# A change to a kernel

A Trainium2 kernel in raw Bass. Each change is traced through the code before it is run; then its result is given, and at the end why.

## The inputs

From the reference program:

~~~python
kernel_name = 'mk_seq_postln_d1_jaxref_r4_17ef04'
~~~

The reference program's inputs, by name, type and shape:

~~~text
L0_attn_x: float32 [32, 512, 256]
L0_attn_Wk: float32 [256, 256]
L0_attn_Wv: float32 [256, 256]
L0_attn_Wr: float32 [256, 256]
L0_attn_Wo: float32 [256, 256]
L0_attn_spatial_decay: float32 [256]
L0_attn_spatial_first: float32 [256]
L0_attn_mix_k: float32 [256]
L0_attn_mix_v: float32 [256]
L0_attn_mix_r: float32 [256]
L0_ffn_attention_mask: float32 [4, 1, 1024, 1024]
L0_ffn_position_ids: int32 [4, 1024]
L0_ffn_router_w: float32 [256, 1]
L0_ffn_router_b: float32 [1]
L0_ffn_wq: float32 [256, 256]
L0_ffn_wk: float32 [256, 256]
L0_ffn_wv: float32 [256, 256]
L0_ffn_wo: float32 [256, 256]
L0_ffn_w1: float32 [256, 1024]
L0_ffn_w2: float32 [1024, 256]
L0_ffn_ln1: float32 [256]
L0_ffn_ln2: float32 [256]
~~~

## The kernel

This version passes the check below. Parts that the changes do not touch are left out, as marked.

~~~python
import concourse.bass as bass
from concourse import mybir
from contextlib import ExitStack
import numpy as np
def rwkv_then_selected_block_kernel(nc, x_chan, w_attn, columns, mask_rows, positions,
                                    router_w, router_b, w_qk, w_v, w_o, w_up, w_down,
                                    out):
    fp32 = mybir.dt.float32
    i32 = mybir.dt.int32
    u32 = mybir.dt.uint32
    ALU = mybir.AluOpType
    ACT = mybir.ActivationFunctionType
    AX = mybir.AxisListType
    P = 128
    B, C, T = x_chan.shape
    CC = C // P
    TJ = T // P
    HALF = C // 4
    EPS = 1e-5
# ... lines 20 to 24 left out
    NP = B // 2
    H, HD = 16, 16
    F = w_up.shape[1]
    FC = F // P
    GP = 2
    NG = NP // GP
    SEQS = ((0, 16), (16, 28), (28, 32))
    SA = 16
    S = 1024
# ... lines 34 to 41 left out
    with ctx:
        def sb(name, shape, dt=fp32):
            return ctx.enter_context(nc.sbuf_tensor(name, shape, dt))
        def sem(name):
            return ctx.enter_context(nc.semaphore(name))
# ... lines 47 to 60 left out
        mhalf = sb("mhalf", [P, 2 * TJ])
# ... lines 62 to 72 left out
        top = [0]
        def place(*shape):
# ... lines 75 to 77 left out
            a = arena[:, top[0]:top[0] + n]
            top[0] += n
            assert top[0] <= ARENA, top[0]
            if len(shape) == 2:
                a = a.rearrange("p (a b) -> p a b", b=shape[1])
            elif len(shape) == 3:
                a = a.rearrange("p (a b c) -> p a b c", b=shape[1], c=shape[2])
            return a
        def both(*shape):
            return [place(*shape), place(*shape)]
        xt = [place(TJ, C) for _ in range(RING)]
        st6 = both(TJ, 6)
        stat = both(TJ, 7)
        nm = both(TJ)
        xc = [place(CC, T) for _ in range(RING)]
        MIXED = top[0]
        xm = both(3, T)
        ek = place(CC, T)
        er = both(CC, T)
        aa = place(CC, T)
        bb = place(CC, T)
        num = both(CC, T)
        den = both(CC, T)
        ld = both(CC, T)
        gg = both(CC, T)
        LAST = 5 * T
        assert top[0] <= ARENA - LAST
        top[0] = ARENA - LAST
# ... lines 106 to 112 left out
        ps = ctx.enter_context(nc.psum_tensor("ps", [P, 8, 512], fp32))
# ... lines 114 to 120 left out
        def half_at(at, a, b):
            return halves[:, at:at + a * b].rearrange("p (a b) -> p a b", b=b)
        wup_hi, wup_lo = half_at(0, CC, F), half_at(CC * F, CC, F)
        wdn_hi, wdn_lo = half_at(2 * CC * F, FC, C), half_at(2 * CC * F + FC * C, FC, C)
# ... lines 125 to 131 stand in the diff
        wseq = [sb("wseq0", [B, T]), sb("wseq1", [B, T])]
        topv = sb("topv", [B, K])
        ties = sb("ties", [B, K])
# ... lines 135 to 148 left out
        sel = sb("sel", [P, 2, NP])
        rowf = sb("rowf", [P, 2, NP])
        row_i = sb("row_i", [P, NP], i32)
        msk_i = sb("msk_i", [P, NP], i32)
# ... lines 153 to 161 left out
        fst = sb("fst", [P, 2, GP, 10])
        dtick = sb("dtick", [P, 1])
        top[0] = 0
        h2T = place(CC, NP * P)
        x1 = place(NP, C)
        top[0] = MIXED
        hn = both(C)
        hnT = both(CC, P)
        rq = both(2 * C)
        rtmp = place(2 * C)
        qT = both(CC, P)
# ... lines 173 to 198 stand in the diff
            return wa[:, q, :, :].rearrange("p c o -> p (c o)") if q < 3 else mask_ring[q % 3]
        def xsel(q):
            return kept[:, q, :] if q < 4 else x_later[:, q - 4, :]
        def xsel_group(g):
            return kept[:, GP * g:GP * (g + 1), :] if GP * g < 4 else x_later[:, GP * g - 4:GP * (g + 1) - 4, :]
# ... lines 204 to 260 left out
        idx_ready = sem("idx_ready")
# ... lines 262 to 284 left out
        qT_done = sem("qT_done")
        kblk_done = sem("kblk_done")
# ... lines 287 to 292 left out
        pT_done = sem("pT_done")
# ... lines 294 to 299 left out
        x1_done = sem("x1_done")
        w_staged = sem("w_staged")
        w_split = sem("w_split")
        w_rounded = sem("w_rounded")
        h2_rounded = sem("h2_rounded")
        h2_split = sem("h2_split")
        u_rounded = sem("u_rounded")
        u_split = sem("u_split")
# ... lines 308 to 310 left out
        hn2_made = sem("hn2_made")
        hn2_turned = sem("hn2_turned")
        h2T_done = sem("h2T_done")
# ... lines 314 to 322 stand in the diff
        x2_pow_done = sem("x2_pow_done")
        outr_ready = sem("outr_ready")
        scattered = sem("scattered")
        rows_in = [sem(f"rows_in{k}") for k in range(8)]
        mrow_in = [sem(f"mrow_in{k}") for k in range(3)]
        chan_v = x_chan.rearrange("b (c p) t -> b p c t", p=P)
        out_v = out.rearrange("b (j p) c -> b p j c", p=P)
# ... lines 330 to 335 stand in the diff
        block = ctx.enter_context(nc.Block())
        DEPTH = 3
        LOOPED = 4
        def periods(eng, period):
            for k in range(RING):
                period(At(0, k))
            with eng.Fori(1, LOOPED) as i:
                for k in range(RING):
                    period(At(i, k))
        def last_periods(period, first=LOOPED * RING, past=B + DEPTH):
            for n in range(first, past):
                period(At(n // RING, n % RING))
# ... lines 348 to 354 left out
        def tables_of(first):
            return 2 if 2 * first + 1 < MB else 1
        def pair(n):
            return At(n // RING, n % RING)
        class At:
            def __init__(self, i, k, ring=RING):
                self.i, self.k, self.ring = i + k // ring, k % ring, ring
                self.n = self.i * ring + self.k
                self.par, self.turn = self.k % 2, self.i * (ring // 2) + self.k // 2
            def back(self, d):
                return At(self.i, self.k - d, self.ring)
            def exists(self):
                return not isinstance(self.n, int) or 0 <= self.n < B
            def below(self, count):
                return not isinstance(self.n, int) or self.n < count
            def is_pair(self, back):
                return not isinstance(self.n, int) or 0 <= self.n - back < NP
            def had(self, d):
                return not isinstance(self.n, int) or self.n >= d
        def by_twos(eng, count, step):
            for n in range(count):
                step(At(n // 2, n % 2, 2))
        @block.sync
        def _(sp):
            sp.dma_start(cols[:, :], columns).then_inc(small_in, 16)
            sp.dma_start(rwb[:, :], router_w.rearrange("(a c) -> a c", a=1).to_broadcast([P, C])).then_inc(small_in, 16)
            sp.dma_start(rbb[:, :], router_b.rearrange("(a c) -> a c", a=1).to_broadcast([P, 1])).then_inc(small_in, 16)
# ... lines 382 to 414 left out
            sp.wait_ge(w_split, 4)
            sp.dma_start(w_stage.rearrange("p (c o) -> p c o", o=C), w_down.rearrange("(c p) o -> p c o", p=P)).then_inc(w_staged, 16)
        @block.gpsimd
        def _(pool):
# ... lines 419 to 423 left out
            g.memset(mhalf[:, :], -0.5).then_inc(consts_made, 1)
# ... lines 425 to 442 left out
            def differences_of(s):
                pool.wait_ge(chan_in[s.k], 48 * (s.i + 1))
                pool.wait_ge(scaled, s.n)
                g.tensor_tensor(diff[:, :], xc[s.k][:, 0, :], xs[s.k][:, :], ALU.subtract).then_inc(diff_made, 1)
# ... lines 447 to 451 left out
            def log_sum_of(s):
                pool.wait_ge(ld_done, s.n + 1)
                pool.wait_ge(ls_done, s.n + 1)
                g.tensor_tensor(ld[s.par][:, :, :], ld[s.par][:, :, :], er[s.par][:, :, :], ALU.add).then_inc(sum_done, 1)
            def gate_of(s):
# ... lines 457 to 460 left out
                g.tensor_tensor(gg[s.par][:, :, :], num[s.par][:, :, :], ld[s.par][:, :, :], ALU.mult).then_inc(g_ready, 1)
            def scale_of(s):
# ... lines 463 to 465 left out
                g.tensor_tensor(stat[s.par][:, :, S1:S2 + 1], stat[s.par][:, :, VE:VN + 1], mhalf[:, 0:2 * TJ].rearrange("p (j a) -> p j a", a=2), ALU.pow).then_inc(s2_done, 1)
                pool.wait_ge(s2_done, s.n + 1)
                g.tensor_tensor(nm[s.par][:, :], stat[s.par][:, :, MEAN], stat[s.par][:, :, S2], ALU.mult).then_inc(nm_done, 1)
                g.tensor_copy(stats_all[:, s.n, :, :], stat[s.par][:, :, :]).then_inc(stats_kept, 1)
            pool.wait_ge(mixed, 1)
            def gather_rows(q, batch):
                pool.wait_ge(idx_ready, batch)
                past = SEQS[group_of(q)][1]
                for k in range(RING):
                    pool.wait_ge(row_out[k], 16 * len(range(k, past, RING)))
                g.indirect_dma_start(xsel(q), None, out_rows[0:past * T, :],
                                     bass.IndirectOffsetOnAxis(ap=row_i[:, q:q + 1], axis=0)).then_inc(rows_in[q % 8], 16)
            def gather_mask(q):
                if q >= 6:
                    pool.wait_ge(mt_turned, q - 2)
                g.indirect_dma_start(mrow(q), None, mask_rows,
                                     bass.IndirectOffsetOnAxis(ap=msk_i[:, q:q + 1], axis=0)).then_inc(mrow_in[q % 3], 16)
            def normed(q):
                pool.wait_ge(rows_in[q % 8], 16 * (q // 8 + 1))
                if q >= 2:
                    pool.wait_ge(hn_turned, q - 1)
                g.tensor_scalar(hn[q % 2], xsel(q), slotval[:, q, 2:3], None, ALU.mult).then_inc(hn_made, 1)
            def x_of(q):
                pool.wait_ge(hn_made, q + 1)
                g.tensor_scalar(xsel(q), xsel(q), slotval[:, q, 0:1], None, ALU.mult).then_inc(x_made, 1)
# ... lines 491 to 497 left out
            def normed2(q):
# ... lines 499 to 501 left out
                g.tensor_scalar(hn2[q % 2], x1[:, q, :], norm2[q % 2][:, 2:3], None, ALU.mult).then_inc(hn2_made, 1)
            def value_tiles_cleared():
# ... lines 504 to 508 left out
                for k in range(RING):
                    g.tensor_copy(vblk[k].rearrange("p b (n d) -> p (b n) d", d=34)[:, :, 32:34], hind[:, :].unsqueeze(1).to_broadcast([P, H, 2])).then_inc(zeros_made, 1)
            def split_weight(n):
                hi, lo = ((wup_hi, wup_lo), (wdn_hi, wdn_lo))[n // 4]
                part = slice(512 * (n % 4), 512 * (n % 4 + 1))
                pool.wait_ge(w_rounded, n // 2 + 1)
                g.tensor_tensor(lo.rearrange("p c o -> p (c o)")[:, part], w_stage[:, part], hi.rearrange("p c o -> p (c o)")[:, part].bitcast(fp32),
                                ALU.subtract).then_inc(w_split, 1)
            def period(at):
                nxt = at.back(-1)
# ... lines 519 to 522 left out
                if at.had(1) and at.back(1).exists():
                    gate_of(at.back(1))
                if nxt.exists():
                    mixes_of(nxt)
                if at.had(2) and at.back(2).exists():
                    scale_of(at.back(2))
# ... lines 529 to 534 left out
                if at.n == 29:
                    for q in range(0, 3):
                        gather_rows(q, 1)
                if at.n == 30:
                    gather_rows(3, 2)
            def attention_begun():
                pool.wait_ge(r_ready, B - 1)
                for q in range(2):
                    normed(q)
                    x_of(q)
                pool.wait_ge(k_ready, B)
                gather_mask(0)
            periods(pool, period)
            last_periods(period, past=B)
            pool.wait_ge(r_ready, B)
            gather_mask(1)
            gate_of(At(0, B - 1))
            gather_mask(2)
# ... lines 553 to 555 left out
                    g.memset(pr[par][:, :, KC:K], 0.0).then_inc(zeros_made, 1)
            for q in range(NP + 4):
                if 4 <= q:
# ... lines 559 to 564 stand in the diff
                if q == 1:
                    scale_of(At(0, B - 1))
                    gather_rows(4, 2)
                    gather_rows(5, 2)
                if q == 3:
                    gather_rows(6, 3)
                    gather_rows(7, 3)
                if q == 5:
                    for late in range(8, 11):
                        gather_rows(late, 4)
# ... lines 575 to 604 stand in the diff
            mm = nc.tensor.matmul
            def keep_warm(bank, count):
                for _ in range(count):
                    mm(ps[:, bank, 0:P], ident[:, :], ident[:, :], start=True, stop=True)
            def projections(s):
                pe.wait_ge(mixed, s.n + 1)
                for m, bank, ready, used in ((0, psK, k_ready, den_done), (1, psV, v_ready, num_done), (2, psR, r_ready, clamp_done)):
# ... lines 612 to 615 left out
                    for o in range(CC):
                        for c in range(CC):
                            rhs = xm[s.par][:, m, :] if c == 0 else xc[s.k][:, c, :]
                            last = mm(bank[:, o, :], wa[:, m, c, o * P:(o + 1) * P], rhs, start=(c == 0), stop=(c == CC - 1))
                    last.then_inc(ready, 1)
            def outputs(s):
# ... lines 622 to 625 left out
                for j in range(TJ):
                    tokens = slice(j * P, (j + 1) * P)
                    for c in range(CC):
                        mm(psY[:, j, c * P:(c + 1) * P], xc[s.k][:, c, tokens], ident[:, :], is_transpose=True, start=(c == 0), stop=False)
                    for c in range(CC):
                        last = mm(psY[:, j, :], gg[s.par][:, c, tokens], wa[:, 3, c, :], start=False, stop=(c == CC - 1))
                last.then_inc(y_ready, 1)
            def period(at):
                if at.exists():
                    projections(at)
                if at.had(1) and at.back(1).exists():
                    outputs(at.back(1))
                if isinstance(at.n, int):
                    selection(at.n)
            def weights_turn(group):
                s0, past = SEQS[group]
                ns = past - s0
                pe.wait_ge(w_ready, group + 1)
                for j in range(TJ):
                    if group == 2:
                        last = mm(ps[32 * j:32 * j + ns, 6, 384:512], weights[:, j, s0:past], ident[:, :], start=True, stop=True)
                    else:
                        last = nc.tensor.transpose(ps[0:ns, 4 + group, j * P:(j + 1) * P], weights[:, j, s0:past], ident[:, :])
                last.then_inc(w_turned, 1)
            def slots_turn(group, bank, col):
                ns = SEQS[group][1] - SEQS[group][0]
                pe.wait_ge(slots_ready, group + 1)
                for j in range(TJ):
                    nc.tensor.transpose(ps[:, bank, col + j * ns:col + (j + 1) * ns], wseq[0][0:ns, j * P:(j + 1) * P], ident[0:ns, 0:ns])
                for h in range(2):
                    last = mm(ps[h * K:(h + 1) * K, bank, col + TJ * ns:col + TJ * ns + ns // 2], thr_rows[0:ns, :], ident[0:ns, h:ns:2], start=True, stop=True)
                last.then_inc(slots_turned, 1)
            def picks(first, past, bank, col):
                pe.wait_ge(oh_made, past)
# ... lines 660 to 737 left out
            def o_turn(at):
                pe.wait_ge(o_done, at.n + 1)
                selection_b_read(at.n + 3)
                if at.had(1):
                    pe.wait_ge(x1_done, at.n)
# ... lines 743 to 745 left out
            def hn_turn(at):
# ... lines 747 to 749 left out
                if at.had(2):
                    pe.wait_ge(qT_done, at.n - 1)
                    pe.wait_ge(kblk_done, at.n - 1)
# ... lines 753 to 755 left out
            def scores(at):
                pe.wait_ge(qT_done, at.n + 1)
                pe.wait_ge(kblk_done, at.n + 1)
                if at.had(1):
                    pe.wait_ge(pT_done, at.n)
# ... lines 761 to 775 left out
            def values(at, v_before):
                pe.wait_ge(pT_done, at.n + 1)
# ... lines 778 to 783 left out
            def project_o(at):
                pe.wait_ge(oT_done, at.n + 1)
                selection_b(at.n + 3)
                for c in range(CC):
                    last = mm(ps[:, 6, 0:C], oT[at.par][:, c, :], wo[:, c, :], start=(c == 0), stop=(c == CC - 1))
                last.then_inc(o_projected, 1)
            def hn2_turn(at, q_before):
                pe.wait_ge(hn2_made, at.n + 1)
                pe.wait_ge(rope_done, q_before)
                for c in range(CC):
                    last = nc.tensor.transpose(ps[:, 7, c * P:(c + 1) * P], hn2[at.par][:, c * P:(c + 1) * P], ident[:, :])
# ... lines 795 to 823 left out
            def att_period(n):
                at = pair(n)
                if n + 1 < NP:
                    hn_turn(pair(n + 1))
                    mask_turn(pair(n + 1))
                if n < NP:
                    project_qk(at)
                if 2 <= n < NP + 2:
                    p_turn(pair(n - 2))
                if n < NP:
# ... lines 834 to 841 stand in the diff
                    qk_turn(at, min(n + 2, NP))
                if n + 1 < NP:
                    mask_pick(pair(n + 1))
                if 4 <= n:
                    hn2_turn(pair(n - 4), min(n + 1, NP))
                if 2 <= n < NP + 2:
# ... lines 848 to 855 stand in the diff
            pe.wait_ge(clamp_done, B)
            pe.wait_ge(den_done, B)
            hn_turn(pair(0))
# ... lines 859 to 861 left out
            hn_turn(pair(1))
            mask_pick(pair(0))
            outputs(At(0, B - 1))
# ... lines 865 to 875 stand in the diff
                        chunk = slice((2 * k + h) * P, (2 * k + h + 1) * P)
                        for c in range(CC):
                            for t, (w, x) in enumerate(((wup_hi, h2_hi), (wup_hi, h2_lo), (wup_lo, h2_hi))):
                                last = mm(ps[:, k, h * GP * P:(h + 1) * GP * P], w[:, c, chunk], x[g.par][:, c, :],
                                          start=(c == 0 and t == 0), stop=(c == CC - 1 and t == 2))
# ... lines 881 to 900 stand in the diff
            a = nc.scalar
            act.wait_ge(ang_ready, 1)
            a.activation(trt, trn, ACT.Sin).then_inc(sin_done, 1)
# ... lines 904 to 939 left out
            def variances_of(s):
                act.wait_ge(aggr_done, s.n + 1)
                a.activation(stat[s.par][:, :, VE], stat[s.par][:, :, VAR], ACT.Copy, bias=EPS)
                a.activation(stat[s.par][:, :, VN], stat[s.par][:, :, VAR], ACT.Copy, scale=1.0 + EPS / 4, bias=EPS * EPS / 4)
                a.activation(stat[s.par][:, :, MEAN], stat[s.par][:, :, MEAN], ACT.Copy, scale=-1.0).then_inc(t2_done, 1)
# ... lines 945 to 950 left out
            def rms_of(group):
                s0, s1 = SEQS[group]
                act.wait_ge(meansq_ready, group + 1)
                a.activation(meansq[:, s0:s1, :], meansq[:, s0:s1, :], ACT.Ln, bias=lnbias[:, 1:2]).then_inc(rms_ln, 1)
                act.wait_ge(rms_ln, group + 1)
# ... lines 956 to 985 left out
            def v_copy(at):
# ... lines 987 to 989 left out
                for b in range(2):
                    for h in range(2):
                        dst = vblk[at.k][h * K:(h + 1) * K, b, :].rearrange("p (n d) -> p n d", d=34)[:, :, h * HD:(h + 1) * HD]
                        src = ps[b * K:(b + 1) * K, 4, 0:C].rearrange("p (n d) -> p n d", d=2 * HD)[:, :, h * HD:(h + 1) * HD]
# ... lines 994 to 1002 left out
            def q_copy(at):
# ... lines 1004 to 1006 left out
                a.activation(qT[at.par].rearrange("p c k -> p (c k)"), ps[:, 5, 0:CC * P], ACT.Copy).then_inc(qT_done, 1)
            def k_copy(at):
# ... lines 1009 to 1011 left out
                last.then_inc(kblk_done, 1)
            def pT_copy(at):
# ... lines 1014 to 1016 left out
                a.activation(pT[at.par].rearrange("p n k -> p (n k)"), ps[:, 0:2, :].rearrange("p b k -> p (b k)"), ACT.Copy).then_inc(pT_done, 1)
            def oT_copy(at):
                act.wait_ge(o_turned, at.n + 1)
                a.activation(oT[at.par].rearrange("p c k -> p (c k)"), ps[:, 6, 0:C], ACT.Copy).then_inc(oT_done, 1)
            def norm2_of(at):
                act.wait_ge(x1_done, at.n + 1)
                a.activation(squares, x1[:, at.n, :], ACT.Square, accum_out=norm2[at.par][:, 0:1]).then_inc(ssq2_done, 1)
                act.wait_ge(ssq2_done, at.n + 1)
                a.activation(norm2[at.par][:, 1:2], norm2[at.par][:, 0:1], ACT.Ln, scale=1.0 / C, bias=lnbias[:, 1:2]).then_inc(ln2_done, 1)
                act.wait_ge(ln2_done, at.n + 1)
                a.activation(norm2[at.par][:, 2:3], norm2[at.par][:, 1:2], ACT.Exp, scale=-0.5).then_inc(rstd2_done, 1)
            def weight_rounded(n):
                hi = (wup_hi, wdn_hi)[n // 2]
                part = slice(1024 * (n % 2), 1024 * (n % 2 + 1))
# ... lines 1031 to 1033 left out
                a.activation(hi.rearrange("p c o -> p (c o)")[:, part], w_stage[:, part], ACT.Copy).then_inc(w_rounded, 1)
            def mask_keep(at):
                act.wait_ge(mask_picked, at.n + 1)
                for b in range(2):
                    block = slice(b * K, (b + 1) * K)
                    last = a.activation(mall[block, at.n, :], ps[block, mask_bank(at.n), 384 + b * K:384 + (b + 1) * K], ACT.Copy)
                last.then_inc(mall_done, 1)
            def h2T_copy(at):
                act.wait_ge(hn2_turned, at.n + 1)
# ... lines 1043 to 1048 stand in the diff
                    hnT_copy(pair(n + 1))
                if n == 2:
                    rows_of(At(0, B - 1))
                if n == 4:
# ... lines 1053 to 1058 stand in the diff
                    v_copy(at)
                if n == 1:
                    variances_of(At(0, B - 1))
                    rows_of(At(0, B - 3))
                    rows_of(At(0, B - 2))
                if 3 <= n < NP + 3:
                    oT_copy(pair(n - 3))
                if n < NP:
                    q_copy(at)
                    k_copy(at)
                if 4 <= n:
                    act.wait_ge(hn2_turned, n - 3)
                if n + 1 < NP:
                    mask_keep(pair(n + 1))
                if 4 <= n:
                    h2T_copy(pair(n - 4))
                if 1 <= n < NP + 1:
                    exp_p(pair(n - 1))
                if n in (10, 11, 15, 16):
                    weight_rounded({10: 0, 11: 1, 15: 2, 16: 3}[n])
            periods(act, period)
            last_periods(period, past=B)
            act.wait_ge(bm_made, 1)
            act.wait_ge(zeros_made, 2 * RING)
# ... lines 1083 to 1107 stand in the diff
            for k in range(RING):
                v.memset(xs[k][0:HALF, 0:1], 0.0).then_inc(edges_zero, 1)
# ... lines 1110 to 1121 left out
            link(v.tensor_tensor(ang.rearrange("p (n d) -> p n d", d=HF), trt[:, 0, 0:MB * TJ].unsqueeze(2).to_broadcast([P, MB * TJ, HF]),
                                 inv[:, :].unsqueeze(1).to_broadcast([P, MB * TJ, HF]), ALU.mult))
            v.tensor_scalar(trn[:, 0, :], ang, TWO_PI_INV, 0.25, ALU.mult, ALU.add)
            link(v.tensor_scalar(trn[:, 1, :], ang, TWO_PI_INV, None, ALU.mult))
            link(v.tensor_scalar(trn, trn, MAGIC, MAGIC, ALU.add, ALU.subtract))
            twice = ang.unsqueeze(1).to_broadcast([P, 2, NT])
            link(v.scalar_tensor_tensor(trt, trn, -C1, twice, ALU.mult, ALU.add))
            link(v.scalar_tensor_tensor(trt, trn, -C2, trt, ALU.mult, ALU.add))
            link(v.scalar_tensor_tensor(trt, trn, -C3, trt, ALU.mult, ALU.add))
            link(v.tensor_scalar(trt[:, 0, :], trt[:, 0, :], HALF_PI, None, ALU.add))
# ... lines 1132 to 1134 left out
            v.tensor_tensor(diff[:, :], xc[0][:, 0, :], xs[0][:, :], ALU.subtract).then_inc(diff_made, 1)
            dve.wait_ge(diff_made, 1)
            for m, done in enumerate((None, scaled, mixed)):
                last = v.scalar_tensor_tensor(xm[0][:, m, :], diff[:, :], mix[:, m:m + 1], xs[0][:, :], ALU.mult, ALU.add)
# ... lines 1139 to 1147 left out
            v.tensor_scalar(hind[:, 0:1], pcol[:, 1:2], -1.0, 1.0, ALU.mult, ALU.add)
            v.tensor_copy(hind[:, 1:2], pcol[:, 1:2]).then_inc(which_half, 1)
            link(v.tensor_scalar(seq[:, :], seq[:, :], pcol[:, 1:2], None, ALU.add))
            v.tensor_scalar(rowb[:, :], seq[:, :], float(T), None, ALU.mult)
            v.tensor_scalar(mskb[:, :], seq[:, :], float(MB - 1), float(S // T * S), ALU.min, ALU.mult)
            v.tensor_scalar(slot_no[:, :], slot_no[:, :], float(KC), None, ALU.min)
            for j in range(TJ):
                last = v.tensor_scalar(tcol[:, j:j + 1], pcol[:, 0:1], float(j * P), None, ALU.add)
            link(last)
            v.tensor_copy(tokval[:, :, :, 3], tcol[:, :].unsqueeze(1).to_broadcast([P, B, TJ]))
# ... lines 1158 to 1165 left out
            for c in range(CC):
                v.tensor_scalar(ewb[:, c, :], ewb[:, c, :], euw[:, 1, c:c + 1], None, ALU.mult).then_inc(ewb_made, 1)
            v.bn_stats(rwst[:, 0:6], rwb[:, :]).then_inc(rw_chain, 1)
            dve.wait_ge(rw_chain, 1)
            v.bn_aggr(rwst[:, 6:8], rwst[:, 0:6]).then_inc(rw_chain, 1)
            dve.wait_ge(rw_chain, 2)
            v.tensor_scalar(rwb[:, :], rwb[:, :], rwst[:, 6:7], None, ALU.subtract).then_inc(rw_chain, 1)
# ... lines 1173 to 1182 left out
            def products_of(s):
                dve.wait_ge(v_ready, s.n + 1)
                dve.wait_ge(ek_done, s.n + 1)
                v.tensor_tensor(psV[:, :, :], ek[:, :, :], psV[:, :, :], ALU.mult).then_inc(ekv_done, 1)
# ... lines 1187 to 1198 left out
            def num_of(s):
                dve.wait_ge(ekv_done, s.n + 1)
                for c in range(CC):
                    v.tensor_tensor_scan(aa[:, c, 1:T], ewb[:, c, 0:T - 1], psV[:, c, 0:T - 1], 0.0, ALU.mult, ALU.add).then_inc(scan_a_done, 1)
# ... lines 1203 to 1241 left out
            def token_weights(g):
                group = slice(*SEQS[g])
# ... lines 1244 to 1249 left out
                v.tensor_scalar(w, w, rbb[:, 0:1], None, ALU.add).then_inc(w_ready, 1)
                v.tensor_tensor(meansq[:, group, :], meansq[:, group, :], sc1, ALU.mult).then_inc(meansq_ready, 1)
                link(v.tensor_tensor(tokval[:, group, :, 0], tokval[:, group, :, 0], sc1, ALU.mult))
                v.tensor_copy(tokval[:, group, :, 1], w)
            def token_halves(g):
                group = slice(*SEQS[g])
# ... lines 1256 to 1259 left out
                v.tensor_tensor(lo, tokval[:, group, :, :], hi.bitcast(fp32), ALU.subtract).then_inc(toks_split, 1)
# ... lines 1261 to 1274 left out
            def top_round(g, n):
                rows, eight = rows_in_use(g), slice(8 * n, 8 * n + 8)
                before = wsrc if n == 0 else wseq[(n - 1) % 2]
                link(v.max(topv[rows, eight], before[rows, :]))
                if n < K // 8 - 1:
                    link(v.match_replace(wseq[n % 2][rows, :], topv[rows, eight], before[rows, :], NEG))
            def slots_chosen(g, part):
# ... lines 1282 to 1291 left out
                else:
                    link(v.scalar_tensor_tensor(e, wsrc[rows, :], last, e, ALU.is_gt, ALU.add))
                    link(v.tensor_tensor_scan(c, one, e, 0.0, ALU.mult, ALU.add))
                    v.tensor_tensor(e, e, c, ALU.mult).then_inc(slots_ready, 1)
            def slots_copied_of(g, bank, col):
                s0, past = SEQS[g]
# ... lines 1298 to 1301 left out
                v.tensor_copy(thr[:, s0 // 2:past // 2], ps[:, bank, col + TJ * ns:col + TJ * ns + ns // 2]).then_inc(slots_copied, 1)
                dve.wait_ge(slots_copied, g + 1)
            def one_hot(q):
                b = 2 * q - SEQS[group_of(q)][0]
                v.tensor_tensor(oh[:, q, :, :].rearrange("p j (h k) -> p j h k", h=2),
                                slot_of[:, :, b:b + 2].unsqueeze(3).to_broadcast([P, TJ, 2, K]),
                                slot_no[:, :].unsqueeze(1).unsqueeze(1).to_broadcast([P, TJ, 2, K]), ALU.is_equal).then_inc(oh_made, 1)
# ... lines 1309 to 1327 left out
            def selection(n):
# ... lines 1329 to 1357 left out
                if n == 31:
                    top_round(1, 1)
            periods(dve, period)
            last_periods(period, past=B)
# ... lines 1362 to 1368 left out
            def softmax_in(at):
# ... lines 1370 to 1373 left out
                mask = mall[:, at.n, :].unsqueeze(1).unsqueeze(1).to_broadcast([P, 4, 4, K])
                raw = ps[:, 0:4, 0:256].rearrange("p t (h k) -> p t h k", k=K)
                v.tensor_tensor(raw, raw, mask, ALU.add).then_inc(s_done, 1)
# ... lines 1377 to 1379 left out
                v.tensor_tensor(sc.rearrange("p (t h) k -> p t h k", t=4)[:, :, :, 0:KC], raw[:, :, :, 0:KC],
                                mx[at.par].rearrange("p (t h) -> p t h", t=4).unsqueeze(3).to_broadcast([P, 4, 4, KC]),
                                ALU.subtract).then_inc(sub_done, 1)
            def rope(at):
# ... lines 1384 to 1391 left out
                cos = trg[:, 0, at.n, :].unsqueeze(1)
                sin = trg[:, 1, at.n, :].unsqueeze(1)
                v.tensor_tensor(dst, src, cos.unsqueeze(1).to_broadcast([P, 2 * H, 2, HF]), ALU.mult)
                for half in range(2):
                    last = v.tensor_tensor(tmp[:, :, half, :], src[:, :, 1 - half, :], sin.to_broadcast([P, 2 * H, HF]), ALU.mult)
                last.then_inc(rope_part, 1)
            def output_of(at):
# ... lines 1399 to 1404 left out
                v.tensor_tensor(osb[at.par].rearrange("p (n h d) -> p n h d", h=2, d=HD), o[:, :, 0:32].rearrange("p n (h d) -> p n h d", h=2),
                                rd[at.par].rearrange("p (n h) -> p n h", h=2).unsqueeze(3).to_broadcast([P, H // 2, 2, HD]),
                                ALU.mult).then_inc(o_done, 1)
            def residual(at):
                dve.wait_ge(o_projected, at.n + 1)
# ... lines 1410 to 1419 stand in the diff
                if n == 4:
                    slots_copied_of(1, 6, 256)
# ... lines 1422 to 1426 left out
                if n == 6:
                    top_round(2, 1)
                if n == 7:
                    keep_values(11, 14, 6, 256, 5)
                if n == 8:
                    top_round(2, 5)
                if n == 9:
                    top_round(2, 7)
# ... lines 1435 to 1439 left out
                    one_hot(15)
                if n == 12:
# ... lines 1442 to 1451 stand in the diff
                    top_round(2, 0)
                    token_halves(2)
# ... lines 1454 to 1456 left out
                if n == 6:
                    top_round(2, 2)
                if n == 7:
                    top_round(2, 3)
                    top_round(2, 4)
                if n == 8:
                    top_round(2, 6)
                if n == 9:
                    slots_chosen(2, 0)
                if n == 12:
# ... lines 1467 to 1472 stand in the diff
                    mask_copy(pair(n + 1))
                if n < NP:
                    rope(at)
                selection_early(n)
                if 1 <= n < NP + 1:
                    softmax_in(pair(n - 1))
                if 2 <= n < NP + 2:
                    output_of(pair(n - 2))
# ... lines 1481 to 1486 stand in the diff
            one_hot(7)
            top_round(1, 2)
            top_round(1, 3)
            mask_copy(pair(1))
# ... lines 1491 to 1509 stand in the diff
            def mlp_period(g):
# ... lines 1511 to 1545 stand in the diff
    import numpy as np
    import concourse.bacc as bacc
    from concourse import mybir as mb
# ... lines 1549 to 1551 left out
    arrays = {
        "x_chan": x.transpose(0, 2, 1),
        "w_attn": np.stack([np.asarray(inputs["L0_attn_" + n]).T for n in ("Wk", "Wv", "Wr", "Wo")]),
        "columns": np.concatenate(
            [np.asarray(inputs["L0_" + n]).reshape(-1, 128).T for n in ("attn_spatial_first", "attn_spatial_decay", "ffn_ln1", "ffn_ln2")]
            + [np.asarray(inputs["L0_attn_mix_" + n])[:128, None] for n in "kvr"], axis=1),
# ... lines 1558 to 1561 left out
        "w_qk": np.concatenate([inputs["L0_ffn_wq"], inputs["L0_ffn_wk"]], axis=1),
# ... lines 1563 to 1572 left out
~~~

## The check

Each version is built for the chip and then run in the instruction-level simulator with its race detector on. The run must end, and the outputs must be finite and agree with the reference within bounds. A version can fail by a data race, a semaphore race, a deadlock, NaN or inf, wrong values, a read of memory that it has not written, or a refusal by the build. The simulator fills memory that was never written with NaN and refuses most reads of bytes that still belong to an earlier tile.

## Change 1, to the kernel above

~~~diff
--- before.py
+++ after.py
@@ -125,7 +125,7 @@
         rest = 2 * CC * F + 2 * FC * C
         h2_hi, h2_lo = ([half_at(rest + (2 * n + i) * CC * GP * P, CC, GP * P) for i in range(2)] for n in range(2))
         rest += 4 * CC * GP * P
-        u_hi, u_lo = half_at(rest, FC, GP * P), half_at(rest + FC * GP * P, FC, GP * P)
+        u_halves = [[half_at(at + i * FC * GP * P, FC, GP * P) for i in range(2)] for at in (rest, 0)]
         psK, psV, psR = ps[:, 0:2, :], ps[:, 2:4, :], ps[:, 4:6, :]
         psY = ps[:, 6:8, :].rearrange("p a (j c) -> p (a j) c", c=C)
         wsrc = sb("wsrc", [B, T])
@@ -173,26 +173,27 @@
         mall = place(NP, K)
         mrt = place(TJ, P)
         x_later = place(NP - 4, C)
-        after_kept = top[0]
         mx = both(H)
         rd = both(H)
         squares = place(C)
         osb = both(C)
+        oT = both(CC, P)
+        hn2 = both(C)
+        after_small = top[0]
         kblk = [place(CC, 2 * P) for _ in range(2)]
         sc = ewb.rearrange("p a (h k) -> p (a h) k", k=K)
         pT = both(H // 2, P)
-        oT = both(CC, P)
-        hn2 = both(C)
         pr = both(H, K)
         mask_ring = [place(T) for _ in range(3)]
         VB = RING * H * 34
         assert top[0] <= ARENA - VB, top[0]
         top[0] = ARENA - VB
         vblk = [place(2, H // 2 * 34) for _ in range(RING)]
-        top[0] = after_kept
+        top[0] = after_small
         uT = both(FC, GP * P)
         x2 = both(GP, C)
         share = both(GP, C)
+        top[0] = MIXED
         outr = place(NP, C)
         w_stage = wa.rearrange("p a b c -> p (a b c)")
         def mrow(q):
@@ -314,9 +315,9 @@
         up_ready = sem("up_ready")
         gelu_done = sem("gelu_done")
         down_ready = sem("down_ready")
-        x2_done = sem("x2_done")
         x2_read = sem("x2_read")
         x2_weighted = sem("x2_weighted")
+        share_done = sem("share_done")
         x2_bn_done = sem("x2_bn_done")
         x2_aggr_done = sem("x2_aggr_done")
         x2_var_ready = sem("x2_var_ready")
@@ -330,6 +331,8 @@
         out_rows = out.rearrange("b t c -> (b t) c")
         def pair_at(g, i):
             return slice(GP * g.n + i, GP * g.n + i + 1) if isinstance(g.n, int) else bass.ds(g.n * GP + i, 1)
+        def u_of(g):
+            return u_halves[1 if g.n == NG - 1 else 0]
         def first_part_over(eng):
             for k in range(RING):
                 eng.wait_ge(row_out[k], 16 * (B // RING))
@@ -559,6 +562,12 @@
                     normed2(q - 4)
                 if q < NP:
                     rope_end(q)
+                if q == 12:
+                    for late in range(14, NP):
+                        gather_rows(late, 6)
+                if q + 2 < NP:
+                    normed(q + 2)
+                    x_of(q + 2)
                 if q == 0:
                     scale_of(At(0, B - 2))
                     scores_padded()
@@ -575,30 +584,28 @@
                 if q == 7:
                     for late in range(11, 14):
                         gather_rows(late, 5)
+                if q + 3 < 14:
+                    gather_mask(q + 3)
                 if q == 12:
                     for late in range(14, NP):
-                        gather_rows(late, 6)
-                    for late in range(14, NP):
                         gather_mask(late)
-                if q + 2 < NP:
-                    normed(q + 2)
-                    x_of(q + 2)
-                if q + 3 < 14:
-                    gather_mask(q + 3)
                 if q in (11, 12, 16, 17):
                     for n in range(2):
                         split_weight({11: 0, 12: 2, 16: 4, 17: 6}[q] + n)
-            def store_group(n):
-                pool.wait_ge(outr_ready, n + 1)
-                for q in range(GP * n, GP * (n + 1)):
-                    g.indirect_dma_start(out_rows, bass.IndirectOffsetOnAxis(ap=row_i[:, q:q + 1], axis=0),
-                                         outr[:, q, :], None).then_inc(scattered, 16)
-            for group in range(NG):
-                pool.wait_ge(x2_var_ready, group + 1)
-                g.tensor_tensor(fst[:, group % 2, :, 9], fst[:, group % 2, :, 8], mhalf[:, 0:GP], ALU.pow).then_inc(x2_pow_done, 1)
-                if group >= 1:
-                    store_group(group - 1)
-            store_group(NG - 1)
+            def store(q):
+                pool.wait_ge(outr_ready, q + 1)
+                g.indirect_dma_start(out_rows, bass.IndirectOffsetOnAxis(ap=row_i[:, q:q + 1], axis=0),
+                                     outr[:, q, :], None).then_inc(scattered, 16)
+            for group in range(NG - 1):
+                pool.wait_ge(x2_var_ready, GP * (group + 1))
+                g.tensor_tensor(fst[:, group % 2, :, 9], fst[:, group % 2, :, 8], mhalf[:, 0:GP], ALU.pow).then_inc(x2_pow_done, GP)
+                for q in range(GP * group, GP * group + GP):
+                    store(q)
+            for i in range(GP):
+                q = NP - GP + i
+                pool.wait_ge(x2_var_ready, q + 1)
+                g.tensor_tensor(fst[:, (NG - 1) % 2, i, 9:10], fst[:, (NG - 1) % 2, i, 8:9], mhalf[:, 0:1], ALU.pow).then_inc(x2_pow_done, 1)
+                store(q)
             pool.wait_ge(scattered, 16 * NP)
         @block.tensor
         def _(pe):
@@ -834,8 +841,10 @@
                     project_v(at)
                 if 3 <= n < NP + 3:
                     o_turn(pair(n - 3))
-                if n > NP:
-                    keep_warm(3, 10)
+                if n >= NP:
+                    pe.wait_ge(qT_done, NP)
+                    pe.wait_ge(kblk_done, NP)
+                    keep_warm(5, 10)
                 if 1 <= n < NP + 1:
                     scores(pair(n - 1))
                 if n < NP:
@@ -848,8 +857,14 @@
                     values(pair(n - 2), min(n + 1, NP))
                 if 4 <= n:
                     pe.wait_ge(h2T_done, n - 3)
+                if n == NP + 2:
+                    up(At(0, 0, 2), 2, 4)
                 if 3 <= n < NP + 3:
                     project_o(pair(n - 3))
+                if n == NP + 1:
+                    pe.wait_ge(w_split, 4)
+                    pe.wait_ge(pT_done, NP)
+                    up(At(0, 0, 2), 0, 2)
                 if n == 2:
                     selection_b(n)
             pe.wait_ge(w2_in, 3 * 16)
@@ -865,11 +880,9 @@
             qk_turn(pair(0), 2)
             mask_turn(pair(1))
             mask_pick(pair(1))
-            for n in range(1, NP + 4):
-                att_period(n)
-            def up(g):
+            def up(g, first=0, past=FC // 2):
                 pe.wait_ge(h2_split, g.n + 1)
-                for k in range(FC // 2):
+                for k in range(first, past):
                     if g.had(1):
                         pe.wait_ge(gelu_done, FC // 2 * (g.n - 1) + k + 1)
                     for h in range(2):
@@ -881,20 +894,22 @@
                     last.then_inc(up_ready, 1)
             def down(g):
                 pe.wait_ge(u_split, g.n + 1)
+                u_hi, u_lo = u_of(g)
                 if g.had(2):
-                    pe.wait_ge(x2_read, g.n - 1)
+                    pe.wait_ge(x2_read, GP * (g.n - 1))
                 for i in range(GP):
                     for f in range(FC):
                         for t, (x, w) in enumerate(((u_hi, wdn_hi), (u_hi, wdn_lo), (u_lo, wdn_hi))):
-                            last = mm(ps[:, 4 + g.par, i * C:(i + 1) * C], x[:, f, i * P:(i + 1) * P], w[:, f, :],
+                            last = mm(ps[:, 4 + 2 * g.par + i, 0:C], x[:, f, i * P:(i + 1) * P], w[:, f, :],
                                       start=(f == 0 and t == 0), stop=(f == FC - 1 and t == 2))
-                last.then_inc(down_ready, 1)
+                    last.then_inc(down_ready, 1)
             def mlp_period(g):
                 if g.back(-1).below(NG):
                     up(g.back(-1))
                 down(g)
+            for n in range(1, NP + 4):
+                att_period(n)
             pe.wait_ge(w_split, 8)
-            up(At(0, 0, 2))
             by_twos(pe, NG, mlp_period)
         @block.scalar
         def _(act):
@@ -1043,6 +1058,12 @@
                 for c in range(CC):
                     last = a.activation(h2T[:, c, bass.ts(at.n, P)], ps[:, 7, c * P:(c + 1) * P], ACT.Copy, scale=gains[:, 1, c:c + 1])
                 last.then_inc(h2T_done, 1)
+            def gelu_of(g):
+                if g.had(2):
+                    act.wait_ge(u_split, g.n - 1)
+                for k in range(FC // 2):
+                    act.wait_ge(up_ready, FC // 2 * g.n + k + 1)
+                    a.activation(uT[g.par][:, 2 * k:2 * k + 2, :].rearrange("p f n -> p (f n)"), ps[:, k, :], ACT.Gelu_apprx_tanh).then_inc(gelu_done, 1)
             def att_period(n):
                 at = pair(n)
                 if n + 1 < NP:
@@ -1053,6 +1074,9 @@
                     first_part_over(act)
                 if 4 <= n:
                     norm2_of(pair(n - 4))
+                if n == NP + 3:
+                    a.preload_act_table(ACT.Gelu_apprx_tanh)
+                    gelu_of(At(0, 0, 2))
                 if 2 <= n < NP + 2:
                     pT_copy(pair(n - 2))
                 if n < NP:
@@ -1083,25 +1107,19 @@
             reciprocal_of(At(0, B - 1))
             hnT_copy(pair(1))
             v_copy(pair(0))
+            variances_of(At(0, B - 2))
             rows_of(At(0, B - 4))
             mask_keep(pair(0))
             evacuation_of(At(0, B - 1))
             q_copy(pair(0))
             k_copy(pair(0))
             mask_keep(pair(1))
-            variances_of(At(0, B - 2))
             for n in range(1, NP + 4):
                 if n == 4:
                     rms_of(2)
                 att_period(n)
-            a.preload_act_table(ACT.Gelu_apprx_tanh)
-            def gelu_of(g):
-                if g.had(2):
-                    act.wait_ge(u_split, g.n - 1)
-                for k in range(FC // 2):
-                    act.wait_ge(up_ready, FC // 2 * g.n + k + 1)
-                    a.activation(uT[g.par][:, 2 * k:2 * k + 2, :].rearrange("p f n -> p (f n)"), ps[:, k, :], ACT.Gelu_apprx_tanh).then_inc(gelu_done, 1)
-            by_twos(act, NG, gelu_of)
+            for g in range(1, NG):
+                gelu_of(At(g // 2, g % 2, 2))
         @block.vector
         def _(dve):
             v = nc.vector
@@ -1410,10 +1428,6 @@
                 dve.wait_ge(x_made, at.n + 1)
                 v.tensor_tensor(x1[:, at.n, :], ps[:, 6, 0:C], xsel(at.n), ALU.add).then_inc(x1_done, 1)
             def selection_early(n):
-                if n == 1:
-                    top_round(1, 4)
-                if n == 2:
-                    top_round(1, 7)
                 if n == 3:
                     keep_values(6, 8, 6, 256, 3)
                     slots_chosen(1, 1)
@@ -1442,10 +1456,12 @@
                     keep_values(14, NP, 6, 256, 6)
             def selection_late(n):
                 if n == 1:
+                    top_round(1, 4)
                     top_round(1, 5)
-                    top_round(1, 6)
                     token_halves(1)
                 if n == 2:
+                    top_round(1, 6)
+                    top_round(1, 7)
                     slots_chosen(1, 0)
                     token_weights(2)
                 if n == 4:
@@ -1467,6 +1483,14 @@
                     v.tensor_copy(sel[:, 0, :], slotval[:, :, 1])
                     link(v.tensor_tensor(sel[:, 1, :], slotval[:, :, 1], thr[:, :], ALU.is_gt))
                     v.tensor_scalar(sel[:, 1, :], sel[:, 1, :], -1.0, 2.0, ALU.mult, ALU.add)
+            def split_h2(g):
+                dve.wait_ge(h2T_done, GP * (g.n + 1))
+                if g.had(2):
+                    dve.wait_ge(up_ready, FC // 2 * (g.n - 1))
+                full = h2T[:, :, bass.ts(g.n, GP * P)]
+                v.tensor_copy(h2_hi[g.par], full).then_inc(h2_rounded, 1)
+                dve.wait_ge(h2_rounded, g.n + 1)
+                v.tensor_tensor(h2_lo[g.par], full, h2_hi[g.par].bitcast(fp32), ALU.subtract).then_inc(h2_split, 1)
             def att_period(n):
                 at = pair(n)
                 if n + 1 < NP:
@@ -1481,6 +1505,9 @@
                 if 3 <= n < NP + 3:
                     residual(pair(n - 3))
                 selection_late(n)
+                if n == NP:
+                    split_h2(At(0, 0, 2))
+                    split_h2(At(0, 1, 2))
             mask_copy(pair(0))
             rope(pair(0))
             one_hot(6)
@@ -1491,19 +1518,13 @@
             statistics_of(At(0, B - 1))
             for n in range(1, NP + 4):
                 att_period(n)
-            dve.wait_ge(x1_done, NP)
-            def split_h2(g):
-                dve.wait_ge(h2T_done, GP * (g.n + 1))
-                if g.had(2):
-                    dve.wait_ge(up_ready, FC // 2 * (g.n - 1))
-                full = h2T[:, :, bass.ts(g.n, GP * P)]
-                v.tensor_copy(h2_hi[g.par], full).then_inc(h2_rounded, 1)
-                dve.wait_ge(h2_rounded, g.n + 1)
-                v.tensor_tensor(h2_lo[g.par], full, h2_hi[g.par].bitcast(fp32), ALU.subtract).then_inc(h2_split, 1)
             def split_u(g):
                 dve.wait_ge(gelu_done, FC // 2 * (g.n + 1))
-                if g.had(1):
-                    dve.wait_ge(down_ready, g.n)
+                u_hi, u_lo = u_of(g)
+                if g.n == NG - 1:
+                    dve.wait_ge(up_ready, FC // 2 * NG)
+                elif g.had(1):
+                    dve.wait_ge(down_ready, GP * g.n)
                 v.tensor_copy(u_hi, uT[g.par]).then_inc(u_rounded, 1)
                 dve.wait_ge(u_rounded, g.n + 1)
                 v.tensor_tensor(u_lo, uT[g.par], u_hi.bitcast(fp32), ALU.subtract).then_inc(u_split, 1)
@@ -1511,35 +1532,42 @@
                 if g.back(-2).below(NG):
                     split_h2(g.back(-2))
                 if g.back(-1).below(NG):
+                    shares(g.back(-1))
                     split_u(g.back(-1))
-                finish(g)
-            def finish(g):
-                x2g, f, pair0 = x2[g.par], fst[:, g.par, :, :], bass.ts(g.n, GP)
-                v.tensor_tensor(share[g.par], xsel_group(g.n), sel[:, 1, pair0].unsqueeze(2).to_broadcast([P, GP, C]), ALU.mult)
-                dve.wait_ge(down_ready, g.n + 1)
-                v.tensor_tensor(x2g, ps[:, 4 + g.par, :].rearrange("p (i c) -> p i c", c=C), x1[:, pair0, :], ALU.add).then_inc(x2_read, 1)
-                dve.wait_ge(x2_read, g.n + 1)
-                v.tensor_tensor(x2g, x2g, sel[:, 0, pair0].unsqueeze(2).to_broadcast([P, GP, C]), ALU.mult).then_inc(x2_weighted, 1)
+                if g.n < NG - 1:
+                    finish(g, range(GP))
+                else:
+                    for i in range(GP):
+                        finish(g, range(i, i + 1))
+            def shares(g):
+                own = slice(GP * g.n, GP * g.n + GP)
+                if g.had(2):
+                    dve.wait_ge(outr_ready, GP * (g.n - 1))
+                weight, rest_of = (sel[:, i, own].unsqueeze(2).to_broadcast([P, GP, C]) for i in range(2))
+                v.tensor_tensor(share[g.par], xsel_group(g.n), rest_of, ALU.mult)
+                v.tensor_tensor(x2[g.par], x1[:, own, :], weight, ALU.mult).then_inc(x2_weighted, 1)
                 dve.wait_ge(x2_weighted, g.n + 1)
-                v.tensor_tensor(x2g, x2g, share[g.par], ALU.add).then_inc(x2_done, 1)
-                dve.wait_ge(x2_done, g.n + 1)
-                for i in range(GP):
-                    last = v.bn_stats(f[:, i, 0:6], x2g[:, i, :])
-                last.then_inc(x2_bn_done, 1)
-                dve.wait_ge(x2_bn_done, g.n + 1)
+                v.tensor_tensor(share[g.par], share[g.par], x2[g.par], ALU.add).then_inc(share_done, 1)
+                dve.wait_ge(share_done, g.n + 1)
+            def finish(g, part):
+                f, past = fst[:, g.par, :, :], GP * g.n + part.stop
+                for i in part:
+                    q = GP * g.n + i
+                    dve.wait_ge(down_ready, q + 1)
+                    v.scalar_tensor_tensor(x2[g.par][:, i, :], ps[:, 4 + 2 * g.par + i, 0:C], sel[:, 0, q:q + 1], share[g.par][:, i, :], ALU.mult, ALU.add).then_inc(x2_read, 1)
+                for i in part:
+                    dve.wait_ge(x2_read, GP * g.n + i + 1)
+                    v.bn_stats(f[:, i, 0:6], x2[g.par][:, i, :]).then_inc(x2_bn_done, 1)
+                dve.wait_ge(x2_bn_done, past)
                 v.memset(dtick[:, :], 0.0)
-                for i in range(GP):
-                    last = v.bn_aggr(f[:, i, 6:8], f[:, i, 0:6])
-                last.then_inc(x2_aggr_done, 1)
-                dve.wait_ge(x2_aggr_done, g.n + 1)
-                v.tensor_scalar(f[:, :, 8], f[:, :, 7], EPS, None, ALU.add).then_inc(x2_var_ready, 1)
-                dve.wait_ge(x2_pow_done, g.n + 1)
-                for i in range(GP):
-                    last = v.tensor_scalar(outr[:, pair_at(g, i), :].rearrange("p a c -> p (a c)"), x2g[:, i, :],
-                                           f[:, i, 6:7], f[:, i, 9:10], ALU.subtract, ALU.mult)
-                last.then_inc(outr_ready, 1)
-            split_h2(At(0, 0, 2))
-            split_h2(At(0, 1, 2))
+                for i in part:
+                    v.bn_aggr(f[:, i, 6:8], f[:, i, 0:6]).then_inc(x2_aggr_done, 1)
+                dve.wait_ge(x2_aggr_done, past)
+                v.tensor_scalar(f[:, part.start:part.stop, 8], f[:, part.start:part.stop, 7], EPS, None, ALU.add).then_inc(x2_var_ready, len(part))
+                dve.wait_ge(x2_pow_done, past)
+                for i in part:
+                    v.tensor_scalar(outr[:, GP * g.n + i, :], x2[g.par][:, i, :], f[:, i, 6:7], f[:, i, 9:10], ALU.subtract, ALU.mult).then_inc(outr_ready, 1)
+            shares(At(0, 0, 2))
             split_u(At(0, 0, 2))
             by_twos(dve, NG, mlp_period)
 def kernel(**inputs):
~~~

### Trace

1. The hunks in order.
- `u_halves`: last group's u moves to offset 0 of `halves`.
- Arena: `oT`, `hn2` move below `after_small`; `uT`, `x2`, `share` start there; `outr` starts at `MIXED`.
- Semaphores: `x2_done` out, `share_done` in. `u_of` is new.
- Pool: gathers and `normed`/`x_of` reordered; `store` per pair.
- PE: `keep_warm` goes to bank 5 from n=16; `up(0)` is split over n=17 and n=18; `down` uses banks 4+2·par+i and increments per pair.
- ACT: `gelu_of(0)` at n=19; `variances_of(B-2)` earlier.
- DVE: top rounds moved; `split_h2(0)`, `split_h2(1)` at n=16; `shares`/`finish` rewritten.

2. Sizes. psY has four 256-column slots, so C=256, T=512, TJ=4, K=64. The weight parts give CC·F=2048, so F=1024, FC=8, NP=16, NG=8. `u_halves[1]` covers [0,2048) and [2048,4096) of `halves`: exactly `wup_hi` and `wup_lo`. Does an up still read them? `split_u(7)` has `dve.wait_ge(up_ready, FC // 2 * NG)`, 32, the count after the last `up(7)`. The skill's TensorE page says matmuls complete in order, so all up reads are over. `wdn` begins at 4096. For g=1..6, `down_ready >= GP * g.n` frees `u_halves[0]`.

3. Arena from MIXED: hn 512, hnT 512, rq 1024, rtmp 512, qT 512, mall 1024, sum 4096. `outr` is 16·256=4096, so it ends where `mrt` begins and `x_later` is safe. Its first write is in `finish(0)` on DVE. Before it `residual(15)` waits `o_projected` 16, which follows the last softmax, rope and hn transposes. The old assertion sees the same total, as the moves only reorder; the second layout shrinks.

4. From `after_small`: kblk [0,1024), pT [1024,3072), pr [3072,5120), mask_ring [5120,6656). uT[0] is [0,2048), uT[1] [2048,4096), x2 [4096,5120), share [5120,6144). Does `gelu_of(0)` at ACT n=19 overwrite a live pT or kblk? It waits `up_ready` 1; PE issues `up(0,0,2)` at n=17 after `values(15)` and after `scores(15)`. All reads are complete. `hn2[1]` is still read at n=19 by `hn2_turn(15)`, and it now lies below `after_small`. x2 and share are first written after `residual(15)`, past the last read of pr and mask_ring. These aliases are ordered.

5. Banks for early up. n=17: `p_turn(15)` fills banks 0 and 1, then `pe.wait_ge(pT_done, NP)` precedes `up(..., 0, 2)`. That releases ACT's read. n=18: banks 2 and 3 hold the scores of pair 15; `o_turn(15)` waits `o_done` 16, after that softmax. `keep_warm(5, 10)` is preceded by `qT_done` and `kblk_done` at 16, so the reads of bank 5 are finished, and it leaves 0-3 to the Gelu reads.

6. Cycles at the end of attention. `up(0)` needs `h2_split` 1: DVE makes it at the end of n=16 after `h2T_done` 2, and the second split needs 4; ACT reached both by n=7. `w_split` 4 comes from Pool q=11,12. At n=17 PE has issued `values(15)` and `project_o(14)` before the up, so DVE and ACT are not starved. At n=18 the up sits before `project_o(15)` but waits on nothing of that pair. At n=19 PE waits for `hn2_made` 16; ACT runs `norm2_of(15)` before the Gelu, which needs `up_ready` 4, already issued. Then `h2T_copy(15)` meets PE's wait for 16. No cycle. It is a Copy, which the ScalarE page places in every table set.

7. Pool order. `normed(q+2)` now precedes the q=1,3,5,7 gathers. q=1 needs row 3 (gathered at period 30); q=2 needs 4 (q=1); q=4 needs 6 (q=3); q=6 needs 8 (q=5); q=9 needs 11 (q=7); q=12 needs 14, gathered just above. `hn_turned` q+1 is already implied by `rope_end(q)`. `gather_mask(15)` still needs `mt_turned` 13, from PE n=11.

8. `variances_of(30)` now precedes `rows_of(28)`, both on stat[0]. Could Pool's `scale_of(30)` overwrite S2 before `rows_of(28)` reads it? The waits (463-465) are left out. The printed att_period has `variances_of(31)` before `rows_of(29)` on stat[1] with `scale_of(31)` at q=1, so t2_done alone could not be guarding that slot there. An explicit guard is thus indicated, though unseen. `aggr_done` 31 must come before DVE's `mask_copy(0)`, since the tail shows only `statistics_of(B-1)`.

9. Top rounds: 4, 5 at n=1, then 6, 7, then `slots_chosen(1, 0)` at n=2. Order 2..7 is kept with `link` waits.

10. `down`/`finish`. down(0) writes banks 4,5; down(1) 6,7; down(2) waits `x2_read` 2, both reads of group 0; down(7) waits 12. Bank 6 for down(1): u_split 2 follows `residual(15)`. Bank 7: `h2T_done` 16 was waited. DVE reads bank 4 at `down_ready` 1 while PE writes bank 5: different banks.

11. Arithmetic: share = xsel·rest + x1·weight; then down·sel0 + share, equal to the former formula. The generator gives sel index 0 to `weight`, 1 to `rest_of`. `scalar_tensor_tensor` has one PSUM tensor, one [P,1] scalar and one SBUF tensor, legal. The removed wait on `x1_done` NP: `shares(0)` reads x1 pairs 0,1, covered by h2T_done in `split_h2`; `shares(7)` in period 6 follows `split_h2(7)` with h2T_done 16. `sel` was written at n=12; the wait on `h2_rounded` at n=16 passes only after that instruction in the FIFO.

12. Reuse: `shares(g)` for g>=2 waits outr_ready 2(g-1), so group g-2 has finished with x2[par] and share[par]. `shares(7)` waits 12, group 5, done in period 5. x2 is rewritten in `finish` after share_done.

13. Counts: group 0 gives x2_var_ready 2, Pool waits 2, pow_done 2. After group 6 both are 14. Last group: 15, pow 15, outr 15, store(14); then 16. DVE waits `past` 15 and 16, the same. Pool's `store` needs outr only after its own pow, so no cycle. Increments of 2 on compute instructions are new here; the skill's overview says compute increments by 1, and does not say that a build refuses 2. The waits use even counts only where the jumps of 2 occur.

14. Names: `up` is defined before the moved att_period loop; `gelu_of`, `split_h2` and `shares` exist before their calls; all `g.n` are Python integers.

15. Weighing: no fault found. Riskiest new access is the last group's u over the up weights, closed by the wait on up_ready 32; next is uT over pT, closed by up_ready. Residual doubt rests on the unseen stat guard and the increment of 2. The forecast is a pass.

Verdict before the run: it passes the check (chance of passing: 83 in 100).

### Result

The version passed the check. It also gave the right result on a Trainium2 chip.

## Why change 1 passed

A near version failed with a data race:

~~~text
RaceCondition: Single-core race (core 0)
READ(msk_i) without proper synchronization with prior op WRITE(msk_i) which is DVE instruction #1019, but this READ is only synchronized with DVE instructions through #1009.
Prior Instruction I-7517 : DVE TensorCopy out=[dt.int32@msk_i_set+6:[[16, 128], [1, 2]]] in=[dt.float32@rowf_set+22:[[32, 128], [1, 2]]]  update:S[idx_ready]++1
[cut]
~~~

From that version to this one:

~~~diff
--- before.py
+++ after.py
@@ -572,6 +572,4 @@
                     scale_of(At(0, B - 2))
                     scores_padded()
-                if q + 3 < 14:
-                    gather_mask(q + 3)
                 if q == 1:
                     scale_of(At(0, B - 1))
@@ -587,4 +585,6 @@
                     for late in range(11, 14):
                         gather_rows(late, 5)
+                if q + 3 < 14:
+                    gather_mask(q + 3)
                 if q == 12:
                     for late in range(14, NP):
~~~

The most exposed place is the Pool reordering. `gather_mask(q)` reads `msk_i[:, q:q + 1]` but has no wait on `idx_ready`. It relies on an earlier `pool.wait_ge(idx_ready, batch)` inside `gather_rows`, on the same queue. At q=3 the loop runs `gather_rows(6, 3)`, which waits for 3, and only afterwards `gather_mask(6)`. The later masks follow likewise: 8 after `gather_rows(late, 4)`, 11 after batch 5, and 14 and 15 after batch 6.

The near version put `if q + 3 < 14: gather_mask(q + 3)` ahead of those gathers. Its message names the write: DVE I-7517 fills `msk_i` from element 6, two elements wide, and increments `idx_ready`. The READ's instruction is not named; `gather_mask(6)` at q=3 is likely, since only batch 2 had been waited for by then. Moving the call below the row gathers is the whole difference. The kernel before the change also had the mask gather after them.

The deciding rule comes from the code and the message: an index read on Pool needs an earlier wait that covers DVE's write of that batch. Much of the rest of the change holds on printed waits, such as `up_ready` 32 before the last u overwrites the up weights; the guard on `stat` is in lines left out.

The trace in hindsight. Steps 2, 4, 5 and 10 close the aliases and banks with waits whose numbers recount correctly: `up_ready` 32, `x2_read` 2 and 12.

The gap is step 7: it checks the `xsel` rows and `mt_turned` 13 but never asks which wait covers the `msk_i` read in `gather_mask`, the risk that broke the near version.

Step 7 also rests on the left-out body of `rope_end`, and step 8 on left-out lines 463-465 and an inferred guard. The pass settles, for this run, the doubts over the stat guard and over the build accepting an increment of 2; the right result on the chip agrees.

To carry over. When calls on one queue are reordered, check for each call without its own wait which earlier call's wait covered what it reads, batch by batch, and that it still comes first.
